# A change to a kernel

A Trainium2 kernel in Tile. Each change is traced through the code before it is run; then its result is given, and at the end why.

## The inputs

From the reference program:

~~~python
kernel_name = 'mk_seq_preln_d1_jaxref_r4_ae8c2d'
_drawn_inputs = setup_inputs
def setup_inputs(seed: int=0):
    np.random.seed(seed)
    _w = jnp.asarray
    def _L0_attn_setup():
        import jax, jax.numpy as jnp
        import numpy as np
        B, N, DIM, H = (2, 512, 256, 16)
        DH = DIM // H
        SCALE = DH ** (-0.5)
        def _rotary_emb(n, d, dtype):
            inv_freq = 1.0 / 10000.0 ** (jnp.arange(0, d, 2, dtype=jnp.float32) / d)
            freqs = jnp.outer(jnp.arange(n, dtype=jnp.float32), inv_freq)
            return jnp.concatenate([freqs, freqs], axis=-1).astype(dtype)
        def _rotate_half(x):
            x1, x2 = jnp.split(x, 2, axis=-1)
            return jnp.concatenate([-x2, x1], axis=-1)
        def _apply_rotary(freqs, t):
            return t * jnp.cos(freqs) + _rotate_half(t) * jnp.sin(freqs)
        key = jax.random.key(seed)
        ks = jax.random.split(key, 4)
        x = jax.random.normal(ks[0], (B, N, DIM), dtype=jnp.float32)
        Wq = jax.random.normal(ks[1], (DIM, DIM), dtype=jnp.float32) * DIM ** (-0.5)
        Wkv = jax.random.normal(ks[2], (DIM, DIM), dtype=jnp.float32) * DIM ** (-0.5)
        Wout = jax.random.normal(ks[3], (DIM, DIM), dtype=jnp.float32) * DIM ** (-0.5)
        bout = jnp.zeros((DIM,), dtype=jnp.float32)
        return {'x': x, 'Wq': Wq, 'Wkv': Wkv, 'Wout': Wout, 'bout': bout}
    _L0_attn_in = _L0_attn_setup()
    def _L0_ffn_setup():
        import jax, jax.numpy as jnp
        import numpy as np
        B, S, D = (4, 1024, 256)
        DD = 4 * D
        N_EXPERTS = 8
        CAPACITY = 1.0
        LN_EPS = 1e-05
        key = jax.random.key(seed)
        ks = jax.random.split(key, 8)
        s1 = 1.0 / np.sqrt(D)
        s2 = 1.0 / np.sqrt(DD)
        return {'x': jax.random.normal(ks[0], (B, S, D), jnp.float32), 'gate_w': jax.random.normal(ks[1], (N_EXPERTS, D), jnp.float32) * 0.02, 'ln_w': jnp.ones((D,), jnp.float32), 'ln_b': jnp.zeros((D,), jnp.float32), 'fc1s': jax.random.normal(ks[2], (N_EXPERTS, DD, D), jnp.float32) * s1, 'b1s': jax.random.normal(ks[3], (N_EXPERTS, DD), jnp.float32) * s1, 'fc2s': jax.random.normal(ks[4], (N_EXPERTS, D, DD), jnp.float32) * s2, 'b2s': jax.random.normal(ks[5], (N_EXPERTS, D), jnp.float32) * s2}
    _L0_ffn_in = _L0_ffn_setup()
    _d = {'L0_attn_x': _L0_attn_in['x'], 'L0_attn_Wq': _L0_attn_in['Wq'], 'L0_attn_Wkv': _L0_attn_in['Wkv'], 'L0_attn_Wout': _L0_attn_in['Wout'], 'L0_attn_bout': _L0_attn_in['bout'], 'L0_ffn_gate_w': _L0_ffn_in['gate_w'], 'L0_ffn_ln_w': _L0_ffn_in['ln_w'], 'L0_ffn_ln_b': _L0_ffn_in['ln_b'], 'L0_ffn_fc1s': _L0_ffn_in['fc1s'], 'L0_ffn_b1s': _L0_ffn_in['b1s'], 'L0_ffn_fc2s': _L0_ffn_in['fc2s'], 'L0_ffn_b2s': _L0_ffn_in['b2s']}
    _x0 = _d['L0_attn_x']
    _d['L0_attn_x'] = jax.random.normal(jax.random.fold_in(jax.random.key(seed), 1), (8, 1024, 256), dtype=_x0.dtype)
    del _x0
    return _d
def setup_inputs(seed=0):
    import zlib
    import numpy as np
    out = dict(_drawn_inputs(seed))
    spreads = {'L0_attn_bout': (0.0, 0.1), 'L0_ffn_ln_w': (1.0, 0.6), 'L0_ffn_ln_b': (0.0, 0.8)}
    factors = {'L0_ffn_b1s': 8.0, 'L0_ffn_b2s': 8.0}
    for name, (base, spread) in spreads.items():
        noise = np.random.default_rng([zlib.crc32(name.encode()), seed]).standard_normal(out[name].shape)
        drawn = base * np.exp(spread * noise) if base else spread * noise
        out[name] = jnp.asarray(drawn.astype(out[name].dtype))
    for name, factor in factors.items():
        out[name] = (out[name] * factor).astype(out[name].dtype)
    return out
~~~

## The kernel

This version passes the check below.

~~~python
from contextlib import ExitStack
import concourse.bass as bass
import concourse.tile as tile
from concourse import mybir
from concourse.masks import make_identity
from concourse._compat import with_exitstack
F32 = mybir.dt.float32
F32R = mybir.dt.float32r
BF16 = mybir.dt.bfloat16
I32 = mybir.dt.int32
AF = mybir.ActivationFunctionType
ALU = mybir.AluOpType
AX = mybir.AxisListType
PSUM = bass.MemoryType.PSUM
DRAM = bass.MemoryType.DRAM
P = 128
H = 16
DH = 16
HS = 32
EPS = 1e-5
@with_exitstack
def preln_attention_moe_kernel(
    ctx: ExitStack,
    tc: tile.TileContext,
    x: bass.AP,
    wq: bass.AP,
    wkv: bass.AP,
    wout: bass.AP,
    bout: bass.AP,
    gate_t: bass.AP,
    ln_w: bass.AP,
    ln_b: bass.AP,
    fc1_t: bass.AP,
    b1_t: bass.AP,
    fc2_t: bass.AP,
    b2: bass.AP,
    cos_t: bass.AP,
    sin_t: bass.AP,
    out: bass.AP,
):
    nc = tc.nc
    B, N, D = x.shape
    E = gate_t.shape[1]
    FF = fc1_t.shape[2]
    T = N // P
    DC = D // P
    FC = FF // P
    NT = B * T
    K = B * N // E
    KT = K // P
    ROW = D + E
    NG = H // 4
    QW = 512
    assert DC == 2 and T == 8 and N == 2 * QW and K % (4 * P) == 0 and KT <= 8
    const = ctx.enter_context(tc.tile_pool(name="const", bufs=1))
    dram = ctx.enter_context(tc.tile_pool(name="scratch", bufs=1, space=DRAM))
    rows_d = dram.tile([B * N, ROW], F32, name="rows_d")
    out_rows = out.rearrange("b n d -> (b n) d")
    ident = const.tile([P, P], F32, name="ident")
    make_identity(nc, ident)
    mhalf = const.tile([P, T], F32, name="mhalf")
    nc.gpsimd.memset(mhalf, -0.5)
    scores = const.tile([P, E, NT], F32, name="scores")
    with ExitStack() as actx:
        wts = actx.enter_context(tc.tile_pool(name="wts", bufs=1))
        side = actx.enter_context(tc.tile_pool(name="side", bufs=2))
        one = actx.enter_context(tc.tile_pool(name="one", bufs=1))
        kq = actx.enter_context(tc.tile_pool(name="kq", bufs=3))
        prob = actx.enter_context(tc.tile_pool(name="prob", bufs=6))
        small = actx.enter_context(tc.tile_pool(name="small", bufs=2))
        ps_e = actx.enter_context(tc.tile_pool(name="ps_e", bufs=2, space=PSUM))
        ps_m = actx.enter_context(tc.tile_pool(name="ps_m", bufs=4, space=PSUM))
        actx.enter_context(tc.manual_schedule())
        T2 = T // 2
        LEAD = 13
        xt_first = side.tile([P, T2, D], F32, tag="x", name="x_0_0")
        nc.sync.dma_start(xt_first, x[0, 0:QW, :].rearrange("(t p) d -> p t d", p=P))
        wqkv = wts.tile([P, DC, 2, D], F32, name="wqkv")
        nc.scalar.dma_start(wqkv[:, :, 0, :], wq.rearrange("(c p) d -> p c d", p=P))
        nc.scalar.dma_start(wqkv[:, :, 1, :], wkv.rearrange("(c p) d -> p c d", p=P))
        cos = wts.tile([P, T, DH // 2], F32, name="cos")
        nc.sync.dma_start(cos, cos_t.rearrange("(t p) d -> p t d", p=P))
        sin = wts.tile([P, T, 2, DH // 2], F32, name="sin")
        nc.sync.dma_start(
            sin.rearrange("p t a d -> p t (a d)"), sin_t.rearrange("(t p) d -> p t d", p=P)
        )
        wo = wts.tile([P, DC, D], F32, name="wo")
        gate = wts.tile([P, DC, HS], F32, name="gate")
        bo = wts.tile([P, D], F32, name="bo")
        VS = DH + 1
        v_bufs = []
        for i in range(2):
            t_ = wts.tile([P, T, H * VS + HS - VS], F32, name=f"v{i}")
            (nc.vector if i == 0 else nc.gpsimd).memset(t_, 1.0)
            v_bufs.append(t_)
        blank = wts.tile([P, 2, QW], F32, name="blank")
        nc.vector.memset(blank, 0.0)
        top_bufs = []
        for i in range(2):
            t_ = wts.tile([P, 2, QW], F32R, name=f"top{i}")
            nc.vector.tensor_copy(t_, blank)
            top_bufs.append(t_)
        ones_f = wts.tile([P, P], F32, name="ones_f")
        nc.vector.memset(ones_f, 1.0)
        ones_r = wts.tile([P, P], F32R, name="ones_r")
        nc.vector.tensor_copy(ones_r, ones_f)
        def load_late_weights():
            nc.sync.dma_start(wo, wout.rearrange("(c p) d -> p c d", p=P))
            nc.gpsimd.memset(gate, 0.0)
            nc.sync.dma_start(gate[:, :, 0:E], gate_t.rearrange("(c p) e -> p c e", p=P))
            nc.sync.dma_start(bo, bout.to_broadcast([P, D]))
        halves, outs, grp = {}, {}, {}
        class Task:
            def __init__(self, gen, after=None):
                self.gen, self.after, self.ready, self.kind = gen, after, -(10**6), "s"
            def advance(self, now):
                got = next(self.gen, None)
                if got is None:
                    self.kind = None
                    if self.after is not None:
                        self.after()
                elif isinstance(got, int):
                    self.ready, self.kind = now + got, "s"
                else:
                    self.kind = got
        def row_stats(src, tag):
            mv = small.tile([P, T2, 2], F32, tag=f"mv_{tag}", name=f"mv_{tag}")
            for t in range(T2):
                if t % 2 == 0:
                    yield "s"
                st = small.tile([P, nc.vector.BN_STATS_DIM], F32, tag="bnst", name="bnst", bufs=4)
                nc.vector.bn_stats(st, src[:, t, :])
                nc.vector.bn_aggr(mv[:, t, :], st)
            ve = small.tile([P, T2], F32, tag=f"ve_{tag}", name=f"ve_{tag}")
            nc.gpsimd.tensor_scalar(ve, mv[:, :, 1], EPS, None, ALU.add)
            rstd = small.tile([P, T2], F32, tag=f"rs_{tag}", name=f"rs_{tag}")
            nc.gpsimd.tensor_tensor(rstd, ve, mhalf[:, 0:T2], ALU.pow)
            return mv, rstd
        def scaled(eng, dst, src, stats):
            mv, rstd = stats
            for t in range(T2):
                eng.tensor_scalar(
                    dst[:, t, :], src[:, t, :], mv[:, t, 0:1], rstd[:, t : t + 1],
                    ALU.subtract, ALU.mult,
                )
        def transposed(src):
            pt = ps_m.tile([P, QW], F32, tag="m", name="ps_t")
            for t in range(T2):
                nc.tensor.transpose(pt[:, t * P : (t + 1) * P], src(t), ident)
            return pt
        def rotate(b, t, pp, qk):
            hd = DH // 2
            first = b == 0
            eng = nc.vector if first else nc.gpsimd
            if first:
                pe = side.tile([P, 2 * D], F32, tag="pe", name="pe")
                raw = pp
            else:
                pe = side.tile([P, 2 * D], F32, tag="pe", name="pe")
                nc.scalar.copy(pe, pp)
                raw = pe
            v4 = raw.rearrange("p (h a d) -> p h a d", a=2, d=hd)
            u = side.tile([P, 2 * H, DH], F32, tag="u", name="u")
            for a in range(2):
                s3 = sin[:, t, a, :].unsqueeze(1).to_broadcast([P, 2 * H, hd])
                eng.tensor_tensor(u[:, :, a * hd : (a + 1) * hd], v4[:, :, 1 - a, :], s3, ALU.mult)
            c4 = cos[:, t, :].unsqueeze(1).unsqueeze(1).to_broadcast([P, 2 * H, 2, hd])
            eng.tensor_tensor(pe.rearrange("p (h a d) -> p h a d", a=2, d=hd), v4, c4, ALU.mult)
            nc.gpsimd.tensor_tensor(
                qk.rearrange("p a d -> p (a d)"), pe, u.rearrange("p h d -> p (h d)"), ALU.add
            )
            kd = v_bufs[b % 2][:, t, 0 : H * VS].rearrange("p (h d) -> p h d", d=VS)[:, :, 0:DH]
            nc.gpsimd.tensor_copy(kd, qk[:, 1, :].rearrange("p (h d) -> p h d", d=DH))
        def split_halves(b, hf, c, s, pt):
            q_d, k_d = halves[b]
            hi = side.tile([P, QW], F32R, tag="hi", name="hi")
            lo = side.tile([P, QW], F32R, tag="lo", name="lo")
            if b == 0:
                nc.scalar.copy(hi, pt)
                nc.vector.tensor_tensor(lo, pt, hi.bitcast(F32), ALU.subtract)
            else:
                full = side.tile([P, QW], F32, tag="full", name="full")
                nc.scalar.copy(full, pt)
                nc.gpsimd.tensor_copy(hi, full)
                nc.gpsimd.tensor_tensor(lo, full, hi.bitcast(F32), ALU.subtract)
            rows = slice(c * P, (c + 1) * P)
            for part, src_t in enumerate((hi, lo)):
                if s == 0:
                    dst = q_d[hf, rows, 2 * part : 2 * part + 2, :]
                else:
                    dst = k_d[rows, part::2, hf * QW : (hf + 1) * QW]
                nc.sync.dma_start(dst, src_t.bitcast(F32).unsqueeze(1).to_broadcast([P, 2, QW]))
        def load_x(b, hf):
            xt = side.tile([P, T2, D], F32, tag="x", name=f"x_{b}_{hf}")
            nc.sync.dma_start(
                xt, x[b, hf * QW : (hf + 1) * QW, :].rearrange("(t p) d -> p t d", p=P)
            )
            return xt
        def prologue(b):
            q_d = dram.tile([2, D, 4, QW], F32, tag="q_d", name=f"q_d{b}", bufs=2)
            k_d = dram.tile([D, 4, N], F32, tag="k_d", name=f"k_d{b}", bufs=2)
            halves[b] = (q_d, k_d)
            if b == 0:
                xts = [xt_first, load_x(b, 1)]
            else:
                xts = [load_x(b, hf) for hf in range(2)]
                yield 2
            qks = []
            for hf in range(2):
                stats = yield from row_stats(xts[hf], "a")
                xn = one.tile([P, T2, D], F32, tag="n", name=f"xn_{b}_{hf}")
                scaled(nc.vector if b == 0 else nc.gpsimd, xn, xts[hf], stats)
                yield 3
                yield "x"
                xnT = one.tile([P, DC, QW], F32, tag="T", name=f"xnT_{b}_{hf}")
                for c in range(DC):
                    pt = transposed(lambda t: xn[:, t, c * P : (c + 1) * P])
                    nc.scalar.copy(xnT[:, c, :], pt)
                qk = side.tile([P, T2, 2, D], F32, tag="qk", name=f"qk_{b}_{hf}")
                qks.append(qk)
                for j in range(T2):
                    yield "x"
                    pp = ps_m.tile([P, QW], F32, tag="m", name="ps_p")
                    for c in range(DC):
                        nc.tensor.matmul(
                            pp,
                            lhsT=xnT[:, c, j * P : (j + 1) * P],
                            rhs=wqkv[:, c].rearrange("p a d -> p (a d)"),
                            start=(c == 0),
                            stop=(c == DC - 1),
                        )
                    rotate(b, T2 * hf + j, pp, qk[:, j])
            for hf in range(2):
                if hf == 1:
                    yield 2
                for c in range(DC):
                    yield "x"
                    for s in range(2):
                        pt = transposed(lambda j: qks[hf][:, j, s, c * P : (c + 1) * P])
                        split_halves(b, hf, c, s, pt)
        def load_keys(i):
            b, g = divmod(i, NG)
            k = kq.tile([P, 2, N], F32R, tag="k", name=f"k_{i}")
            for pair in range(2):
                d0 = DH * (4 * g + 2 * pair)
                nc.sync.dma_start(
                    k.bitcast(F32)[:, pair, :],
                    halves[b][1][d0 : d0 + 2 * DH].rearrange("d j n -> (d j) n"),
                )
            grp[i] = {"k": k, "q": []}
        def load_queries(i, hf):
            b, g = divmod(i, NG)
            q = kq.tile([P, 2, QW], F32R, tag="q", name=f"q_{i}_{hf}", bufs=4)
            for pair in range(2):
                d0 = DH * (4 * g + 2 * pair)
                nc.sync.dma_start(
                    q.bitcast(F32)[:, pair, :],
                    halves[b][0][hf, d0 : d0 + 2 * DH].rearrange("d j n -> (d j) n"),
                )
            grp[i]["q"].append(q)
        def row_max(i, step, h):
            t, kh = divmod(step, 2)
            k, q = grp[i]["k"], grp[i]["q"][t // T2]
            if step % T == 0 and h == 0:
                grp[i]["nm"] = small.tile([P, 2, 4, T2], F32, tag="nm", name="nm")
            pt = ps_m.tile([P, QW], F32, tag="m", name="ps_x")
            r, j = 64 * (h % 2), t % T2
            nc.tensor.matmul(
                pt,
                lhsT=q[r : r + 64, h // 2, j * P : (j + 1) * P],
                rhs=k[r : r + 64, h // 2, kh * QW : (kh + 1) * QW],
                start=True,
                stop=True,
            )
            nc.vector.tensor_reduce(
                grp[i]["nm"][:, kh, h, j : j + 1], pt, AX.X, ALU.max, negate=True
            )
        def lay_max(i, hf):
            nm = grp[i]["nm"]
            both = small.tile([P, 4, T2], F32, tag="both", name="both")
            nc.vector.tensor_tensor(both, nm[:, 0], nm[:, 1], ALU.min)
            parts = small.tile([P, 4, 2, T2], F32R, tag="parts", name="parts")
            nc.vector.tensor_copy(parts[:, :, 0, :], both)
            nc.vector.tensor_tensor(
                parts[:, :, 1, :], both, parts[:, :, 0, :].bitcast(F32), ALU.subtract
            )
            yield "y"
            pt = ps_m.tile([P, QW], F32, tag="m", name="ps_l")
            nc.tensor.transpose(
                pt[0 : 8 * T2, 0:P],
                parts.bitcast(F32).rearrange("p h s t -> p (h s t)"),
                ident,
            )
            rows = small.tile([8 * T2, P], F32, tag="mrows", name="mrows")
            nc.scalar.copy(rows, pt[0 : 8 * T2, 0:P])
            top = top_bufs[hf]
            for h in range(4):
                for part in range(2):
                    r = 64 * (h % 2) + part
                    nc.sync.dma_start(
                        top.bitcast(F32)[r : r + 1, h // 2, :],
                        rows[T2 * (2 * h + part) : T2 * (2 * h + part + 1), :],
                    )
        def score_pass(i, half, kt, h, last, pt):
            k, q = grp[i]["k"], grp[i]["q"][half]
            r, pair = 64 * (h % 2), h // 2
            nc.tensor.matmul(
                pt[:, h % 2, :],
                lhsT=ones_r[r : r + 64, :]
                if last
                else k[r : r + 64, pair, kt * P : (kt + 1) * P],
                rhs=(top_bufs[half] if last else q)[r : r + 64, pair, :],
                start=not last,
                stop=last,
            )
        def step_pair(pair, max_job, exp_job):
            e0, e1 = 2 * pair, 2 * pair + 1
            if exp_job is None:
                for h in (e0, e1):
                    row_max(*max_job, h)
                return None
            pt = ps_e.tile([P, 2, QW], F32, tag="e", name="ps_s")
            if max_job is not None:
                row_max(*max_job, e0)
            score_pass(*exp_job, e1, False, pt)
            score_pass(*exp_job, e0, False, pt)
            score_pass(*exp_job, e1, True, pt)
            score_pass(*exp_job, e0, True, pt)
            e = prob.tile([P, 2, QW], F32, tag="e", name="e")
            nc.scalar.activation(
                e.rearrange("p h q -> p (h q)"),
                pt.rearrange("p h q -> p (h q)"),
                AF.Exp,
                scale=DH**-0.5,
            )
            if max_job is not None:
                row_max(*max_job, e1)
            return e
        def weigh_values(i, half, chunk):
            b, g = divmod(i, NG)
            pa = ps_m.tile([P, QW], F32, tag="m", name="ps_av")
            for n, (kt, es) in enumerate(chunk):
                for h in range(4):
                    c = VS * (4 * g + h)
                    nc.tensor.matmul(
                        pa[HS * h : HS * (h + 1), :],
                        lhsT=v_bufs[b % 2][:, kt, c : c + HS],
                        rhs=es[h // 2][:, h % 2, :],
                        start=(n == 0),
                        stop=(n == len(chunk) - 1),
                    )
            if chunk[0][0] == 0:
                grp[i]["av"] = small.tile([P, QW], F32, tag="av", name="av")
                nc.scalar.copy(grp[i]["av"], pa)
            else:
                av = grp[i]["av"]
                part = small.tile([P, QW], F32, tag="avp", name="avp", bufs=3)
                nc.scalar.copy(part, pa)
                nc.gpsimd.tensor_tensor(av, av, part, ALU.add)
                if chunk[-1][0] == T - 1:
                    urgent.append(Task(divide(i, half, av)))
        def divide(i, half, av):
            b, g = divmod(i, NG)
            yield 2
            yield "x"
            pt = ps_m.tile([P, T2, 4, HS], F32, tag="m", name="ps_d")
            for t in range(T2):
                nc.tensor.transpose(
                    pt[:, t].rearrange("p h d -> p (h d)"), av[:, t * P : (t + 1) * P], ident
                )
            if b not in outs:
                outs[b] = side.tile([P, T, D], F32, tag="ao", name=f"ao_{b}")
            rden = small.tile([P, T2, 4, 1], F32, tag="rden", name="rden")
            nc.vector.reciprocal(rden, pt[:, :, :, DH : DH + 1])
            dst = outs[b][:, T2 * half : T2 * (half + 1), 4 * g * DH : 4 * (g + 1) * DH]
            nc.vector.tensor_tensor(
                dst.rearrange("p t (h d) -> p t h d", h=4),
                pt[:, :, :, 0:DH],
                rden.to_broadcast([P, T2, 4, DH]),
                ALU.mult,
            )
            finished[(i, half)] = True
        finished = {}
        def epilogue(b, hf):
            ao = outs[b]
            tok = slice(hf * QW, (hf + 1) * QW)
            xt = one.tile([P, T2, D], F32, tag="xr", name=f"xr_{b}_{hf}")
            nc.sync.dma_start(xt, x[b, tok, :].rearrange("(t p) d -> p t d", p=P))
            nc.gpsimd.tensor_tensor(
                xt, xt, bo.unsqueeze(1).to_broadcast([P, T2, D]), ALU.add
            )
            yield "x"
            aoT = one.tile([P, DC, QW], F32, tag="aoT", name=f"aoT_{b}_{hf}")
            for c in range(DC):
                pt = transposed(lambda t: ao[:, T2 * hf + t, c * P : (c + 1) * P])
                nc.scalar.copy(aoT[:, c, :], pt)
            for t2 in range(T2 // 2):
                yield "x"
                po = ps_m.tile([P, 2, D], F32, tag="m", name="ps_o")
                for j in range(2):
                    t = 2 * t2 + j
                    for c in range(DC):
                        nc.tensor.matmul(
                            po[:, j, :],
                            lhsT=aoT[:, c, t * P : (t + 1) * P],
                            rhs=wo[:, c, :],
                            start=(c == 0),
                            stop=(c == DC - 1),
                        )
                sl = xt[:, 2 * t2 : 2 * t2 + 2, :]
                nc.vector.tensor_tensor(sl, po, sl, ALU.add)
            stats = yield from row_stats(xt, "b")
            xf = one.tile([P, T2, D], F32, tag="xf", name=f"xf_{b}_{hf}")
            scaled(nc.gpsimd, xf, xt, stats)
            nc.gpsimd.tensor_tensor(xt, xt, xf, ALU.add)
            nc.sync.dma_start(out[b, tok, :].rearrange("(t p) d -> p t d", p=P), xt)
            yield 2
            stats = yield from row_stats(xf, "c")
            rows = side.tile([P, T2, ROW], F32, tag="rows", name=f"rows_{b}_{hf}")
            scaled(nc.gpsimd, rows[:, :, 0:D], xf, stats)
            yield "x"
            xfT = one.tile([P, DC, QW], F32, tag="aoT", name=f"xfT_{b}_{hf}")
            for c in range(DC):
                pt = transposed(lambda t: xf[:, t, c * P : (c + 1) * P])
                nc.scalar.copy(xfT[:, c, :], pt)
            yield "y"
            pg = ps_m.tile([P, QW], F32, tag="m", name="ps_g")
            for c in range(DC):
                for t in range(T2):
                    nc.tensor.matmul(
                        pg[HS * t : HS * (t + 1), 0:P],
                        lhsT=gate[:, c, :],
                        rhs=xfT[:, c, t * P : (t + 1) * P],
                        start=(c == 0),
                        stop=(c == DC - 1),
                    )
            lg = small.tile([P, P], F32, tag="lg", name="lg")
            nc.scalar.copy(lg, pg[:, 0:P])
            yield "y"
            pl = ps_m.tile([P, QW], F32, tag="m", name="ps_gt")
            nc.tensor.transpose(pl[:, 0:P], lg, ident)
            pl = pl[:, 0:P].rearrange("p (t e) -> p t e", t=T2)[:, :, 0:E]
            lm = small.tile([P, T2], F32, tag="lm", name="lm")
            nc.vector.tensor_reduce(lm, pl, AX.X, ALU.max)
            z = small.tile([P, T2, E], F32, tag="z", name="z")
            nc.vector.tensor_tensor(
                z, pl, lm.unsqueeze(2).to_broadcast([P, T2, E]), ALU.subtract
            )
            nc.scalar.activation(z, z, AF.Exp)
            yield "s"
            sm = small.tile([P, T2], F32, tag="sm", name="sm")
            nc.vector.tensor_reduce(sm, z, AX.X, ALU.add)
            rs = small.tile([P, T2], F32, tag="rsm", name="rsm")
            nc.vector.reciprocal(rs, sm)
            sc = rows[:, :, D:ROW]
            nc.vector.tensor_tensor(sc, z, rs.unsqueeze(2).to_broadcast([P, T2, E]), ALU.mult)
            t0 = b * T + hf * T2
            nc.gpsimd.tensor_copy(scores[:, :, t0 : t0 + T2].rearrange("p e t -> p t e"), sc)
            nc.sync.dma_start(
                rows_d[t0 * P : (t0 + T2) * P, :].rearrange("(t p) d -> p t d", p=P), rows
            )
        urgent, starts, ends = [], [], []
        n_steps = B * NG * 2 * T
        ready = {}
        def run_pieces(s, heavy, light=True):
            for tasks in (urgent, starts, ends):
                first = tasks is not urgent
                for task in list(tasks)[: 1 if first else None]:
                    if task.ready > s or task.kind == "x" and heavy < 1:
                        continue
                    if task.kind == "y" and not light:
                        continue
                    if task.kind == "x":
                        heavy -= 1
                    task.advance(s)
                    if task.kind is None:
                        tasks.remove(task)
        def finish(tasks):
            while tasks:
                task = tasks[0]
                task.advance(0)
                if task.kind is None:
                    tasks.remove(task)
        def mark_ready(b):
            def mark():
                ready[b] = True
            return mark
        loads = []
        for i in range(B * NG):
            loads.append((16 * (i - 2) if i > 2 else -(10**6), i // NG, load_keys, (i,)))
            for hf in range(2):
                n = 2 * i + hf
                loads.append((8 * (n - 3) if n > 3 else -(10**6), i // NG, load_queries, (i, hf)))
        def run_loads(s):
            while loads and loads[0][0] <= s and ready.get(loads[0][1]):
                _, _, fn, args = loads.pop(0)
                fn(*args)
        starts.append(Task(prologue(0), mark_ready(0)))
        finish(starts)
        run_loads(-(10**6))
        load_late_weights()
        before = []
        for s in range(-LEAD, n_steps + 1):
            i, step = divmod(s, 2 * T)
            b, g = divmod(i, NG)
            half, kt = divmod(step, T)
            m = s + LEAD
            mi, mstep = divmod(m, 2 * T)
            with_max, with_exp = m < n_steps, 0 <= s < n_steps
            if with_max and mstep == 0 and mi % NG == 0 and not ready.get(mi // NG):
                finish(starts)
            if s >= 0 and g == 0 and step == 0 and b + 1 < B:
                starts.append(Task(prologue(b + 1), mark_ready(b + 1)))
                while len(ends) > 2:
                    finish(ends[:1])
                    ends.pop(0)
            run_loads(s)
            if with_exp or with_max:
                es = []
                for pair in range(2):
                    es.append(
                        step_pair(
                            pair,
                            (mi, mstep) if with_max else None,
                            (i, half, kt) if with_exp else None,
                        )
                    )
                if with_exp:
                    if s % 2 == 0 and before:
                        weigh_values(*before[0][:2], [c[2] for c in before])
                        before = []
                    before.append((i, half, (kt, es)))
            elif before:
                weigh_values(*before[0][:2], [c[2] for c in before])
            if with_max and mstep % T == T - 1:
                task = Task(lay_max(mi, mstep // T))
                urgent.append(task)
                task.advance(s)
            odd = s % 2 == 1 or not with_max or not with_exp
            run_pieces(s, 1 if odd else 0, odd)
            for hf in range(2):
                if s >= 0 and b < B and finished.pop((NG * b + NG - 1, hf), None):
                    ends.append(Task(epilogue(b, hf)))
                if b > 0 and finished.pop((NG * b - 1, hf), None):
                    ends.append(Task(epilogue(b - 1, hf)))
        finish(urgent)
        for hf in range(2):
            if finished.pop((NG * B - 1, hf), None):
                ends.append(Task(epilogue(B - 1, hf)))
        finish(ends)
    wpool = ctx.enter_context(tc.tile_pool(name="wpool", bufs=2))
    sel = ctx.enter_context(tc.tile_pool(name="sel", bufs=1))
    it = ctx.enter_context(tc.tile_pool(name="it", bufs=2))
    act = ctx.enter_context(tc.tile_pool(name="act", bufs=2))
    hot = ctx.enter_context(tc.tile_pool(name="hot", bufs=2))
    weights = {}
    def load_weights(e):
        w1 = wpool.tile([P, DC, FF], F32, tag="w1", name=f"w1_{e}")
        nc.sync.dma_start(w1, fc1_t[e].rearrange("(c p) f -> p c f", p=P))
        w2 = wpool.tile([P, FC, D], F32, tag="w2", name=f"w2_{e}")
        nc.sync.dma_start(w2, fc2_t[e].rearrange("(c p) d -> p c d", p=P))
        weights[e] = (w1, w2)
    load_weights(0)
    lnw = sel.tile([P, DC], F32, name="lnw")
    nc.scalar.dma_start(lnw, ln_w)
    lnb = sel.tile([P, DC], F32, name="lnb")
    nc.scalar.dma_start(lnb, ln_b)
    b1 = sel.tile([P, E * FC], F32, name="b1")
    nc.scalar.dma_start(b1, b1_t)
    b2b = sel.tile([P, E, D], F32, name="b2b")
    nc.scalar.dma_start(
        b2b.rearrange("p e d -> p (e d)"),
        b2.rearrange("e d -> (e d)").unsqueeze(0).to_broadcast([P, E * D]),
    )
    ones = sel.tile([P, P], F32, name="ones")
    nc.gpsimd.memset(ones, 1.0)
    earlier = sel.tile([P, P], F32, name="earlier")
    nc.gpsimd.affine_select(
        out=earlier, in_=ones, compare_op=ALU.is_gt, fill=0.0, base=0,
        pattern=[[1, P]], channel_multiplier=-1,
    )
    carry = sel.tile([P, 2 * E, NT], F32, name="carry")
    nc.gpsimd.memset(carry, 1.0)
    nc.gpsimd.memset(carry[:, :, 0:1], 0.0)
    lane_i = sel.tile([P, P], I32, name="lane_i")
    nc.gpsimd.iota(lane_i, pattern=[[1, P]], base=0, channel_multiplier=0)
    lane = sel.tile([P, P], BF16, name="lane")
    nc.vector.tensor_copy(lane, lane_i)
    part_i = sel.tile([P, 1], I32, name="part_i")
    nc.gpsimd.iota(part_i, pattern=[[0, 1]], base=0, channel_multiplier=1)
    part = sel.tile([P, 1], F32, name="part")
    nc.vector.tensor_copy(part, part_i)
    with tc.tile_pool(name="ps_sel", bufs=2, space=PSUM) as ps_sel:
        thr = sel.tile([P, E], I32, name="thr")
        nc.vector.memset(thr, 0)
        for bit in range(29, -1, -1):
            cand = it.tile([P, E], I32, tag="cand", name="cand")
            nc.vector.tensor_scalar(cand, thr, 1 << bit, None, ALU.bitwise_or)
            ge = it.tile([P, E, NT], F32, tag="ge", name="ge")
            nc.vector.tensor_tensor(
                ge, scores, cand.bitcast(F32).unsqueeze(2).to_broadcast([P, E, NT]), ALU.is_ge
            )
            cnt = it.tile([P, E], F32, tag="cnt", name="cnt")
            nc.vector.tensor_reduce(cnt, ge, AX.X, ALU.add)
            tot = ps_sel.tile([P, E], F32, tag="tot", name="tot")
            nc.tensor.matmul(tot, lhsT=ones, rhs=cnt, start=True, stop=True)
            keep = it.tile([P, E], I32, tag="keep", name="keep")
            nc.vector.tensor_scalar(
                keep, tot, float(K) - 0.5, float(1 << bit), ALU.is_ge, ALU.mult
            )
            nc.vector.tensor_tensor(thr, thr, keep, ALU.bitwise_or)
        above = sel.tile([P, 2, E, NT], F32, name="above")
        thr_b = thr.bitcast(F32).unsqueeze(2).to_broadcast([P, E, NT])
        nc.vector.tensor_tensor(above[:, 0], scores, thr_b, ALU.is_gt)
        nc.vector.tensor_tensor(above[:, 1], scores, thr_b, ALU.is_equal)
        per_tile = ps_sel.tile([P, 2, E * NT], F32, tag="cum", name="per_tile")
        in_tile = ps_sel.tile([P, 2, E * NT], F32, tag="cum", name="in_tile")
        for s in range(2):
            src = above[:, s].rearrange("p e t -> p (e t)")
            nc.tensor.matmul(per_tile[:, s, :], lhsT=ones, rhs=src, start=True, stop=True)
            nc.tensor.matmul(in_tile[:, s, :], lhsT=earlier, rhs=src, start=True, stop=True)
        pertile = sel.tile([P, 2 * E, NT], F32, name="pertile")
        nc.scalar.copy(
            pertile.rearrange("p r t -> p (r t)"), per_tile.rearrange("p s c -> p (s c)")
        )
        upto = sel.tile([P, 2 * E, NT], F32, name="upto")
        nc.vector.tensor_tensor_scan(
            upto.rearrange("p r t -> p (r t)"),
            carry.rearrange("p r t -> p (r t)"),
            pertile.rearrange("p r t -> p (r t)"),
            0.0,
            ALU.mult,
            ALU.add,
        )
        rank = sel.tile([P, 2 * E, NT], F32, name="rank")
        nc.vector.tensor_tensor(rank, upto, pertile, ALU.subtract)
        rank_f = rank.rearrange("p r t -> p (r t)")
        nc.vector.tensor_tensor(
            rank_f, in_tile.rearrange("p s c -> p (s c)"), rank_f, ALU.add
        )
    n_above = upto[:, 0:E, NT - 1 : NT].to_broadcast([P, E, NT])
    tie_rank = sel.tile([P, E, NT], F32, name="tie_rank")
    nc.vector.tensor_tensor(tie_rank, rank[:, E : 2 * E, :], n_above, ALU.add)
    in_k = sel.tile([P, E, NT], F32, name="in_k")
    nc.vector.tensor_scalar(in_k, tie_rank, float(K) - 0.5, None, ALU.is_lt)
    nc.vector.tensor_tensor(above[:, 1], above[:, 1], in_k, ALU.mult)
    FAR = 64.0 * P
    place = sel.tile([P, E, NT], F32, name="place")
    nc.vector.tensor_scalar(place, rank[:, 0:E, :], FAR, None, ALU.subtract)
    nc.vector.tensor_tensor(place, place, above[:, 0], ALU.mult)
    nc.vector.tensor_scalar(tie_rank, tie_rank, FAR, None, ALU.subtract)
    nc.vector.tensor_tensor(tie_rank, tie_rank, above[:, 1], ALU.mult)
    nc.vector.tensor_tensor(place, place, tie_rank, ALU.add)
    place_i = sel.tile([P, E, NT], I32, name="place_i")
    nc.vector.tensor_scalar(place_i, place, FAR, None, ALU.add)
    part_of = sel.tile([P, 2, E, NT], I32, name="part_of")
    nc.vector.tensor_scalar(part_of[:, 0], place_i, 127, None, ALU.bitwise_and)
    nc.vector.tensor_scalar(part_of[:, 1], place_i, 7, None, ALU.logical_shift_right)
    split = sel.tile([P, 2, E, NT], BF16, name="split")
    nc.vector.tensor_copy(split, part_of)
    ps_t = ctx.enter_context(tc.tile_pool(name="ps_t", bufs=1, space=PSUM))
    ps_h = ctx.enter_context(tc.tile_pool(name="ps_h", bufs=3, space=PSUM))
    ps_o = ctx.enter_context(tc.tile_pool(name="ps_o", bufs=2, space=PSUM))
    ps_i = ctx.enter_context(tc.tile_pool(name="ps_i", bufs=1, space=PSUM))
    def token_list(e):
        low = hot.tile([P, NT, P], BF16, tag="low", name=f"low_{e}")
        nc.vector.tensor_tensor(
            low,
            split[:, 0, e, :].unsqueeze(2).to_broadcast([P, NT, P]),
            lane.unsqueeze(1).to_broadcast([P, NT, P]),
            ALU.is_equal,
        )
        high = hot.tile([P, NT, KT], BF16, tag="high", name=f"high_{e}")
        nc.vector.tensor_tensor(
            high,
            split[:, 1, e, :].unsqueeze(2).to_broadcast([P, NT, KT]),
            lane[:, 0:KT].unsqueeze(1).to_broadcast([P, NT, KT]),
            ALU.is_equal,
        )
        ids = hot.tile([P, NT, 2, KT], BF16, tag="ids", name=f"ids_{e}")
        nc.vector.tensor_scalar(ids[:, :, 0, :], high, part, None, ALU.mult)
        nc.vector.tensor_tensor(
            ids[:, :, 1, :],
            high,
            lane[:, 0:NT].unsqueeze(2).to_broadcast([P, NT, KT]),
            ALU.mult,
        )
        pi = ps_i.tile([P, 2, KT], F32, tag="pi", name="ps_i")
        for t in range(NT):
            nc.tensor.matmul(
                pi.rearrange("p a k -> p (a k)"),
                lhsT=low[:, t, :],
                rhs=ids[:, t].rearrange("p a k -> p (a k)"),
                start=(t == 0),
                stop=(t == NT - 1),
            )
        base = it.tile([P, KT], F32, tag="base", name="base")
        nc.vector.tensor_scalar(base, pi[:, 1, :], float(P), None, ALU.mult)
        idx = it.tile([P, KT], I32, tag="idx", name=f"idx_{e}", bufs=3)
        nc.vector.tensor_tensor(idx, pi[:, 0, :], base, ALU.add)
        return idx
    def gather(e, idx, half):
        g = act.tile([P, 4, ROW], F32, tag="g", name=f"g_{e}_{half}")
        for j in range(4):
            t = 4 * half + j
            nc.gpsimd.indirect_dma_start(
                out=g[:, j, :],
                out_offset=None,
                in_=rows_d[:, :],
                in_offset=bass.IndirectOffsetOnAxis(ap=idx[:, t : t + 1], axis=0),
            )
        return g
    def expert(e, idx, half, g):
        w1, w2 = weights[e]
        pt = ps_t.tile([P, DC, 4, P], F32, tag="pt", name="ps_y")
        for c in range(DC):
            for j in range(4):
                nc.tensor.transpose(pt[:, c, j, :], g[:, j, c * P : (c + 1) * P], ident)
        yT = act.tile([P, DC, 512], F32, tag="yT", name=f"yT_{e}_{half}")
        for c in range(DC):
            nc.vector.tensor_scalar(
                yT[:, c, :],
                pt[:, c].rearrange("p j q -> p (j q)"),
                lnw[:, c : c + 1],
                lnb[:, c : c + 1],
                ALU.mult,
                ALU.add,
            )
        hT = act.tile([P, FC, 512], F32, tag="hT", name=f"hT_{e}_{half}")
        for f in range(FC):
            ph = ps_h.tile([P, 512], F32, tag="ph", name="ps_h")
            for c in range(DC):
                nc.tensor.matmul(
                    ph,
                    lhsT=w1[:, c, f * P : (f + 1) * P],
                    rhs=yT[:, c, :],
                    start=(c == 0),
                    stop=(c == DC - 1),
                )
            nc.scalar.activation(
                hT[:, f, :], ph, AF.Gelu_apprx_tanh, bias=b1[:, e * FC + f : e * FC + f + 1]
            )
        for j in range(4):
            t = 4 * half + j
            po = ps_o.tile([P, D], F32, tag="po", name="ps_o")
            for f in range(FC):
                nc.tensor.matmul(
                    po,
                    lhsT=hT[:, f, j * P : (j + 1) * P],
                    rhs=w2[:, f, :],
                    start=(f == 0),
                    stop=(f == FC - 1),
                )
            o = act.tile([P, D], F32, tag="o", name="o", bufs=4)
            nc.vector.tensor_tensor(o, po, b2b[:, e, :], ALU.add)
            nc.vector.tensor_scalar(o, o, g[:, j, D + e : D + e + 1], None, ALU.mult)
            nc.gpsimd.indirect_dma_start(
                out=out_rows[:, :],
                out_offset=bass.IndirectOffsetOnAxis(ap=idx[:, t : t + 1], axis=0),
                in_=o,
                in_offset=None,
                compute_op=ALU.add,
            )
    n_half = KT // 4
    jobs = [(e, half) for e in range(E) for half in range(n_half)]
    lists = {0: token_list(0)}
    gathered = gather(0, lists[0], 0)
    for n, (e, half) in enumerate(jobs):
        if half == 0 and e + 1 < E:
            load_weights(e + 1)
            lists[e + 1] = token_list(e + 1)
        now = gathered
        if n + 1 < len(jobs):
            e2, half2 = jobs[n + 1]
            gathered = gather(e2, lists[e2], half2)
        expert(e, lists[e], half, now)
def _rotary_tables(n, d):
    import numpy as np
    power = (np.arange(0, d, 2, dtype=np.float32) / np.float32(d)).astype(np.float64)
    inv = np.float32(1.0) / np.power(10000.0, power).astype(np.float32)
    freq = np.outer(np.arange(n, dtype=np.float32), inv).astype(np.float32).astype(np.float64)
    cos, sin = np.cos(freq).astype(np.float32), np.sin(freq).astype(np.float32)
    return cos, np.concatenate([-sin, sin], axis=1)
def kernel(**inputs):
    import numpy as np
    import concourse.bacc as bacc
    from concourse.bass_utils import run_bass_kernel_spmd
    a = {k: np.asarray(v) for k, v in inputs.items()}
    x = a["L0_attn_x"]
    d = x.shape[2]
    n_exp, ff = a["L0_ffn_b1s"].shape
    cos, sin = _rotary_tables(x.shape[1], DH)
    arrays = {
        "x": x,
        "wq": a["L0_attn_Wq"],
        "wkv": a["L0_attn_Wkv"],
        "wout": a["L0_attn_Wout"],
        "bout": a["L0_attn_bout"].reshape(1, d),
        "gate_t": a["L0_ffn_gate_w"].T,
        "ln_w": a["L0_ffn_ln_w"].reshape(d // P, P).T,
        "ln_b": a["L0_ffn_ln_b"].reshape(d // P, P).T,
        "fc1_t": a["L0_ffn_fc1s"].transpose(0, 2, 1),
        "b1_t": a["L0_ffn_b1s"].reshape(n_exp * ff // P, P).T,
        "fc2_t": a["L0_ffn_fc2s"].transpose(0, 2, 1),
        "b2": a["L0_ffn_b2s"],
        "cos_t": cos,
        "sin_t": sin,
    }
    arrays = {f"in_{k}": np.ascontiguousarray(v) for k, v in arrays.items()}
    nc = bacc.Bacc("TRN2", target_bir_lowering=False, num_devices=1)
    args = [
        nc.dram_tensor(k, v.shape, mybir.dt.from_np(v.dtype), kind="ExternalInput").ap()
        for k, v in arrays.items()
    ]
    args.append(nc.dram_tensor("out_0", x.shape, F32, kind="ExternalOutput").ap())
    with tile.TileContext(nc) as tc:
        preln_attention_moe_kernel(tc, *args)
    r = run_bass_kernel_spmd(nc, [arrays], core_ids=[0])
    return r.results[0]["out_0"]
~~~

## The check

Each version is built for the chip and then run in the instruction-level simulator with its race detector on. The run must end, and the outputs must be finite and agree with the reference within bounds. A version can fail by a data race, a semaphore race, a deadlock, NaN or inf, wrong values, a read of memory that it has not written, or a refusal by the build. The simulator fills memory that was never written with NaN and refuses most reads of bytes that still belong to an earlier tile. Tile gives a tile its slot at its first write; tiles of one tag take their slots in the order in which the code first writes them, while other ready work may be reordered; a deadlock over slots is found when the kernel is built. The race detector takes semaphore waits and drains, with what follows from them, as order. Queue order serves between TensorE's matmuls and transposes, except in the row-tile case below; on another engine it does not order a compute instruction's write after an earlier compute instruction's read, whatever the distance. It also counts as data races, when nothing orders them, two engines on one PSUM bank and 32-partition quadrant, reads included; two matmuls from different row tiles of one tiling mode into one bank and quadrant; and two Pool instructions in which different Q7 cores both read or both write the same 16 partitions, the cores being counted from each operand's start partition. A wait on an engine's compute instruction covers its earlier compute instructions. Most reads of SBUF or PSUM bytes last written under another tensor's name are refused, padding included.

## Change 1, to the kernel above

~~~diff
--- before.py
+++ after.py
@@ -93,7 +93,7 @@
             t_ = wts.tile([P, T, H * VS + HS - VS], F32, name=f"v{i}")
             (nc.vector if i == 0 else nc.gpsimd).memset(t_, 1.0)
             v_bufs.append(t_)
-        blank = wts.tile([P, 2, QW], F32, name="blank")
+        blank = prob.tile([P, 2, QW], F32, tag="e", name="blank")
         nc.vector.memset(blank, 0.0)
         top_bufs = []
         for i in range(2):
@@ -205,20 +205,28 @@
             else:
                 xts = [load_x(b, hf) for hf in range(2)]
                 yield 2
-            qks = []
+            qks, xns = [], []
+            def normalised(hf):
+                stats = yield from row_stats(xts[hf], "a")
+                xn = side.tile([P, T2, D], F32, tag="n", name=f"xn_{b}_{hf}")
+                scaled(nc.vector if b == 0 else nc.gpsimd, xn, xts[hf], stats)
+                xns.append(xn)
+            yield from normalised(0)
+            yield 3
             for hf in range(2):
-                stats = yield from row_stats(xts[hf], "a")
-                xn = one.tile([P, T2, D], F32, tag="n", name=f"xn_{b}_{hf}")
-                scaled(nc.vector if b == 0 else nc.gpsimd, xn, xts[hf], stats)
-                yield 3
                 yield "x"
                 xnT = one.tile([P, DC, QW], F32, tag="T", name=f"xnT_{b}_{hf}")
                 for c in range(DC):
-                    pt = transposed(lambda t: xn[:, t, c * P : (c + 1) * P])
+                    pt = transposed(lambda t: xns[hf][:, t, c * P : (c + 1) * P])
                     nc.scalar.copy(xnT[:, c, :], pt)
                 qk = side.tile([P, T2, 2, D], F32, tag="qk", name=f"qk_{b}_{hf}")
                 qks.append(qk)
+                other = normalised(1) if hf == 0 else None
                 for j in range(T2):
+                    if other is not None:
+                        kind = next(other, None)
+                        if kind is not None:
+                            yield kind
                     yield "x"
                     pp = ps_m.tile([P, QW], F32, tag="m", name="ps_p")
                     for c in range(DC):
@@ -509,8 +517,11 @@
             with_max, with_exp = m < n_steps, 0 <= s < n_steps
             if with_max and mstep == 0 and mi % NG == 0 and not ready.get(mi // NG):
                 finish(starts)
-            if s >= 0 and g == 0 and step == 0 and b + 1 < B:
-                starts.append(Task(prologue(b + 1), mark_ready(b + 1)))
+            if s == 0 or s > 0 and g == NG - 1 and step == T:
+                nb = b + 1 + (s > 0)
+                if nb < B:
+                    starts.append(Task(prologue(nb), mark_ready(nb)))
+            if s > 0 and g == 0 and step == 0:
                 while len(ends) > 2:
                     finish(ends[:1])
                     ends.pop(0)
~~~

### Trace

**Step 1. The diff, hunk by hunk.**
- Hunk 1: `blank` moves from `wts` to `prob`, tag "e" (6 slots, [P, 2, 512] F32), shared with the exp tiles `e`.
- Hunk 2a: the normalisation becomes the generator `normalised(hf)`; `xn` moves from `one` (bufs=1) to `side` (bufs=2), tag "n"; half 0 is normalised before the `hf` loop.
- Hunk 2b: the transposes read `xns[hf]`; `normalised(1)` is stepped once per `j` trip of half 0.
- Hunk 3: `prologue(nb)` is queued at `s == 0` and at `g == 3, step == 8` instead of `g == 0, step == 0`; the `ends` trimming gets its own condition. It touches the tags "x", "n", "T", "qk", "q_d", "k_d" and the persistent `v_bufs`.

**Step 2. `blank` in tag "e".** `nc.vector.memset(blank, 0.0)` writes it and two `tensor_copy(t_, blank)` read it, all before the first `step_pair`. It is the first write of the tag, takes one slot and is released after the second copy. The shape equals that of `e`. At an even step `before` holds 2 steps × 2 tiles and the current step adds 2, giving 6 live tiles; `blank` is free long before the sixth. No slot cycle arises.

**Step 3. Space.** `wts` loses 2·512·4 = 4096 B per partition. Tag "n" goes from one slot of 4·256·4 = 4096 B to two. The net change is zero.

**Step 4. Does `normalised(1)` finish?** `row_stats` yields "s" at t = 0 and t = 2.
- j = 0: `next` stops at the t = 0 yield.
- j = 1: stats for t = 0, 1 are emitted, and it stops at t = 2.
- j = 2: stats for t = 2, 3, `ve`, `rstd`, `scaled` and `xns.append` run; the generator ends and `kind` is None.
- j = 3: the exhausted generator returns None.

So `xns[1]` exists and is written before `hf = 1` reads it. The tags `mv_a`, `ve_a`, `rs_a` have 2 slots for two halves. `xns[0]` has been read by the transposes before `xns[1]` is written, in a second slot.

**Step 5. When each prologue is queued.** A batch spans 64 steps. `s == 0` gives nb = 1. `g == 3, step == 8` is s = 64b + 56, with nb = b + 2: s = 56 queues prologue(2), s = 120 prologue(3), s = 376 prologue(7); s = 440 gives nb = 8 and is skipped. Each batch from 1 to 7 is queued once. The deadline `finish(starts)` for batch n is at m = 64n, s = 64n − 13: batch 1 at s = 51, batch 2 at s = 115. At s = 56 prologue(1) is therefore complete and prologue(2) is the head of `starts`, 8 steps earlier than the old s = 64.

**Step 6. The shared buffer.** prologue(b+2) writes `v_bufs[(b+2) % 2]`, which is `v_bufs[b % 2]`:
`kd = v_bufs[b % 2][:, t, 0 : H * VS]...` then `nc.gpsimd.tensor_copy(kd, ...)`.
It is one persistent tile, so Tile orders accesses by program order and gives no fresh slot. The reader is `lhsT=v_bufs[b % 2][:, kt, c : c + HS]` in `weigh_values`. Question: is any `rotate` of batch 2 for tile t emitted before the last batch-0 read of tile t?

Batch-0 reads in the last half (i = 3, half 1, kt = s − 56): kt 0, 1 are weighed at s = 58; kt 2, 3 at s = 60; kt 4, 5 at s = 62; kt 6, 7 at s = 64. Within a step `weigh_values` comes before `run_pieces`.

**Step 7. prologue(2) by hand.** The task advances at most once per step; kind "x" needs an odd step with `heavy` unspent.
- s = 56: two `load_x`, `yield 2`, ready = 58.
- s = 58: reaches the first "s" of `row_stats`.
- s = 59: stats t = 0, 1.
- s = 60: stats t = 2, 3, `scaled`, `yield 3`, ready = 63.
- s = 63: reaches `yield "x"`.
- s = 65 at the earliest: transposes into `xnT`, then "s" from `other`.
- s = 66: reaches `yield "x"`.
- s = 67 at the earliest: projection and `rotate(2, 0, ...)`.

The first write of `v_bufs[0]` is thus emitted at s ≥ 67, after the last batch-0 read at s = 64. An urgent `divide` that takes `heavy` only delays it. The same offsets hold for b = 5: queued at 376, last read at 384, first write at 387 or later. The write follows the reads in program order, and Tile places the wait from GpSimd on the matmuls.

**Step 8. Could `finish(starts)` rush a prologue?** It fires only at s = 64n − 13 when batch n is not ready. At s = 115 `starts` holds at most prologue(2), since prologue(3) is queued at s = 120. No prologue two batches ahead is run early.

**Step 9. Slots of the earlier loads.** Tag "x" (2 slots): the tiles of batch 1 were last read by `scaled` in prologue(1), emitted by s = 51, so the loads at s = 56 wait only on earlier instructions. Tags "n", "qk" and "T" likewise had their batch-1 readers emitted by s = 51.

DRAM tags "q_d"/"k_d": batch 2 against batch 0. The last batch-0 loads are `load_keys(3)` at 16 and `load_queries` n = 7 at 32. The first write by `split_halves(2, ...)` comes after eight `rotate` calls, past s = 67. `halves[2]` is a new key and leaves `halves[0]` and `halves[1]` intact.

**Step 10. Loads against readiness.** `run_loads` pops only when `ready.get(...)` is set, and at s = 64n − 13 `finish(starts)` precedes `run_loads(s)`, which precedes `step_pair`. The entry for `load_queries(4, 1)` is due at 8·6 = 48 ≤ 51, so keys and queries of group 4 are loaded before `row_max` at m = 64. An earlier prologue only brings `ready` forward.

**Step 11. The `ends` trimming.** It still runs at `g == 0, step == 0`. It drops s = 0, where `ends` is empty, and gains s = 512. Each batch adds two epilogues; at s = 512 those of batch 6 were queued near s = 445 to 453, and at most one of batch 7 is queued. With about 60 steps and six heavy pieces each, and no prologue competing after s = 435, those of batch 6 are done, so `len(ends) > 2` is false. At other boundaries the shifted use of `heavy` changes timing slightly; an epilogue pair needs 4 "x" pieces each, among 32 odd steps shared with 8 divides and 14 prologue pieces, 30 in all, as before the change. This count corrects the six above: four "x" and two "y" per epilogue. Tag "ao" (2 slots): `outs[b+2]` is first written about 64 + 13 steps after batch b ends, by which point those epilogues have been emitted.

**Step 12. Engine neighbours.** The interleaved `row_stats` uses no PSUM tile, and every `ps_m` tile is still allocated and consumed within one piece. For b > 0 `scaled` on GpSimd now sits between `rotate` calls; all operands start at partition 0 over 128 partitions, so each Q7 core keeps its own 16 partitions, the mapping the Trainium skill gives in "GPSIMD Engine Reference". For b = 0 it runs on VectorE with all inputs starting at partition 0.

**Step 13. Weighing.** No fault was followed to a failure. The riskiest new access is the `tensor_copy(kd, ...)` into `v_bufs[b % 2]` by the prologue two batches ahead; the `yield 2`, `yield 3` and odd-step "x" gating put it at s ≥ 67 against a last read at s = 64. The remaining doubt is the tight budget of heavy pieces for the epilogues under the manual schedule. The version is expected to pass.

Verdict before the run: it passes the check (chance of passing: 85 in 100).

### Result

The version deadlocked.

~~~text
DeadlockException: Deadlock detected!
Tile ao_4_11847 (needed by I-11850, InstTensorTensor from kernel.py::384) is waiting for a slot of tag 'ao' of pool 'side' (bufs=2); all of that tag's slots are held by ao_2_6401, ao_3_9087.
Tile ps_x_11886 (needed by I-11887, InstMatmult from kernel.py::276) is waiting for a slot of tag 'm' of pool 'ps_m' (bufs=4); all of that tag's slots are held by ps_d_11842, ps_x_11864, ps_x_11873, ps_x_11877.
Tile q_18_1_12016 (needed by I-12017, InstDMACopy from kernel.py::264) is waiting for a slot of tag 'q' of pool 'kq' (bufs=4); all of that tag's slots are held by q_16_1_10639, q_17_0_10952, q_17_1_11347, q_18_0_11695.
If the tiles on a line above must be live at the same time, raise bufs= for their tag or give some of them another tag.
  line 827, in kernel: with tile.TileContext(nc) as tc:
~~~

## Trying a fix

The first line says `ao_4`, in the `tensor_tensor` of `divide`, waits while `ao_2` and `ao_3` hold both slots. `run_pieces` serves `starts` before `ends`. Odd steps congruent to 3 mod 8 go to `divide`; the earlier prologue takes 14 others, from offset 1 through 39, leaving ten per batch, only offset 33 before 41. Serial epilogues therefore lag. At s = 256 `ends` holds epilogues (2,0), (2,1), (3,0); trimming to two finishes only (2,0). Epilogue (2,1) can transpose `ao_2` at 289 earliest, but `divide(16, 0)` writes `ao_4` at 267. Moving `Task(prologue(nb), ...)` eight steps forward set this off. The `ps_x` and `q_18_1` waits likely follow from it. A repair can emit both epilogues of batch b-2 before batch b divides; trimming to one does so at every boundary, keeping the early prologue.

~~~diff
--- before.py
+++ after.py
@@ -523,5 +523,5 @@
                     starts.append(Task(prologue(nb), mark_ready(nb)))
             if s > 0 and g == 0 and step == 0:
-                while len(ends) > 2:
+                while len(ends) > 1:
                     finish(ends[:1])
                     ends.pop(0)
~~~

At s = 64b only epilogues of b-2 and (b-1, 0) can be queued, since (b-1, 1) arrives at 64b + 3. Keeping one leaves no reader of `ao` b-2 unemitted before the divide at 64b + 11. The forced epilogue runs in a burst, but each `ps_m` tile is consumed within its piece and the single-buffer tags are reused only after earlier readers. No tile is added, so space is unchanged. The remaining risk is a race that the deadlock hid. Chance of passing: 90 in 100.

The patched version passed the check.

The passing run confirms that trimming `ends` to one removes the deadlock and bares no second fault; the margin at each boundary is still a hand count, and the patched version was not run on a chip. The patch cures the fault. It keeps the early prologue but gives up spreading any forced epilogue over later steps. The flush of the epilogues of batch b-2 could also stand just before the first `divide` of batch b; that was not run.

## Why change 1 failed

In a two-slot tag no slot cycle arises when the last reader of tile n is emitted before the first write of tile n + 2. Otherwise the writer can wait, and under `tc.manual_schedule()`, where each engine keeps the written order, work queued behind it can block the reader. The original trimmed to two as well; its prologue, queued at the boundary, left steps free early in the batch and in its pause between the halves, putting those transposes at s = 255 (hand count).

On a chip. The build stops while the instructions are being ordered, so no program exists and nothing reaches a chip.

The trace in hindsight. Step 11 went wrong: "30 in all, as before the change" and "by which point those epilogues have been emitted". It compared totals and assumed that free steps come when needed. Carrying step 7's count to the prologue's end, and `ends` over four batches, would have shown the lag.

"As before" is also false: by hand count the original spent 13 prologue pieces in budget, `finish(starts)` flushed the fourteenth, and offsets 1, 5, 7, 23, 25 stayed free. The margin is 72 steps from queuing `epilogue(b, 1)` at 64b + 67 to the write at 64b + 139. Batch 6's epilogues queue at 443 and 451, not 445 to 453. "Gains s = 512" is incomplete: the old condition held `b + 1 < B`, so the trimming also gains s = 448.

Step 7's bound of s ≥ 67 holds; `divide` takes s = 67, so the first `rotate` is at 69. Step 13 named the tight budget but did not step through it. The trace named no second fault, and the run of the patched version showed none.

To carry over. When a change shifts one task in a hand-written emission schedule with a shared per-step budget, run the lower-priority tasks step by step over several batches. For each tag with k slots, check that the last reader of tile n is emitted before the first write of tile n + k, or else that nothing the reader needs is queued behind that write.
